# A change to a kernel

A Trainium2 kernel in raw Bass. Each change is traced through the code before it is run; then its result is given, and at the end why.

## The inputs

From the reference program:

~~~python
kernel_name = 'mk_vit_tower_d1_tok_img256_r4_4801e3'
~~~

The reference program's inputs, by name, type and shape:

~~~text
x: float32 [4, 1, 224, 224]
L0_tok_pe_w: float32 [64, 1, 4, 4]
L0_tok_pe_b: float32 [64]
L0_tok_pe_ng: float32 [64]
L0_tok_pe_nb: float32 [64]
L0_tok_n1g: float32 [2, 64]
L0_tok_n1b: float32 [2, 64]
L0_tok_qkv_w: float32 [2, 192, 64]
L0_tok_qkv_b: float32 [2, 192]
L0_tok_rpb: float32 [2, 169, 8]
L0_tok_proj_w: float32 [2, 64, 64]
L0_tok_proj_b: float32 [2, 64]
L0_tok_n2g: float32 [2, 64]
L0_tok_n2b: float32 [2, 64]
L0_tok_w1: float32 [2, 256, 64]
L0_tok_b1: float32 [2, 256]
L0_tok_w2: float32 [2, 64, 256]
L0_tok_b2: float32 [2, 64]
L0_attn_ln1_g: float32 [64]
L0_attn_ln1_b: float32 [64]
L0_attn_qkv_w: float32 [64, 192]
L0_attn_qkv_b: float32 [192]
L0_attn_bias_table: float32 [1023]
L0_attn_scale: float32 []
L0_attn_proj_w: float32 [64, 64]
L0_attn_proj_b: float32 [64]
L0_attn_ln2_g: float32 [64]
L0_attn_ln2_b: float32 [64]
L0_ffn_gamma: float32 [64]
L0_ffn_beta: float32 [64]
L0_ffn_Wr: float32 [64, 8]
L0_ffn_br: float32 [8]
L0_ffn_W1: float32 [8, 64, 128]
L0_ffn_b1: float32 [8, 128]
L0_ffn_W2: float32 [8, 128, 64]
L0_ffn_b2: float32 [8, 64]
~~~

## The kernel

This version passes the check below. Parts that the changes do not touch are left out, as marked.

~~~python
import concourse.bass as bass
from concourse import mybir
from contextlib import ExitStack
F32 = mybir.dt.float32
BF16 = mybir.dt.bfloat16
U32 = mybir.dt.uint32
ALU = mybir.AluOpType
ACT = mybir.ActivationFunctionType
AX = mybir.AxisListType.X
B, HW, C = 4, 56, 64
PAIRS = B // 2
TP = 2 * HW
GW = 8
GROUPS = HW // GW
HALF = GW // 2 * TP
WS, NH, HD = 7, 8, 8
WN = WS * WS
NW = HW // WS
SHIFT = WS // 2
SCALE = HD ** -0.5
SLOT = 64
# ... lines 22 to 29 left out
AK = 96
E, HID = 8, 128
# ... lines 32 to 45 left out
SIGNALS = {
# ... lines 47 to 90 left out
    "outputs_ready": "TensorE: a chunk's outputs",
    "outputs_staged": "GpSimd: a group's outputs are in the projection's buffer",
    "patchT_ready": "VectorE: transposed patches are in SBUF",
# ... lines 94 to 100 stand in the diff
    "qk_ready": "TensorE: a chunk's queries and keys",
    "queries_evacuated": "ScalarE: a chunk's queries are in SBUF",
    "queries_split": "VectorE: a query tile's low part",
# ... lines 104 to 128 left out
def build(nc, img, out, d):
    d["dens"] = nc.dram_tensor("dens", (B * N,), F32).ap()
    ctx = ExitStack()
    with ctx:
        def sb(name, shape, dt=F32):
            return ctx.enter_context(nc.sbuf_tensor(name, shape, dt))
# ... lines 135 to 137 left out
            def at(self, n):
                return n + self.past
        on = {name: Signal(name) for name in (*LOADS, *SIGNALS)}
        def ended(**counts):
            for name, n in counts.items():
                on[name].past += n
# ... lines 144 to 149 left out
        ident = sb("ident", [128, 128])
# ... lines 151 to 157 left out
        bank = [ctx.enter_context(nc.psum_tensor(f"bank{i}", [128, 512], F32)) for i in range(8)]
        def col(name, p0=0, p1=C):
            return cols[p0:p1, COLS.index(name):COLS.index(name) + 1]
# ... lines 161 to 200 left out
            e.wait_ge(on["evacuated"].sem, on["evacuated"].at(2 * n))
# ... lines 202 to 225 left out
        with ExitStack() as part:
# ... lines 227 to 243 left out
                    e.memset(neghalf[:], -0.5).then_inc(on["cleared"].sem, 1)
                    e.memset(px[:, :, :, 4 * HW:], 0.0).then_inc(on["cleared"].sem, 1)
                    e.memset(xr[:, PAIRS * HW:, :], 0.0).then_inc(on["cleared"].sem, 1)
                    e.wait_ge(on["cleared"].sem, on["cleared"].at(3))
                    def body(n, p, w, p1, w1):
                        norm_gpsimd(e, n)
                        e.wait_ge(on["normalised"].sem, on["normalised"].at(n + 1))
                        e.tensor_tensor(gained[:], normed[:, p], row("peg"), ALU.mult).then_inc(on["gain_applied"].sem, 1)
                        e.wait_ge(on["gain_applied"].sem, on["gain_applied"].at(n + 1))
                        e.tensor_tensor(group(p, w), gained[:], row("pen"), ALU.add).then_inc(on["embedded"].sem, 1)
                        e.wait_ge(on["embedded"].sem, on["embedded"].at(n + 1))
# ... lines 255 to 259 left out
                    e.wait_ge(on["cleared"].sem, on["cleared"].at(3))
# ... lines 261 to 291 left out
                    def body(n, p, w, p1, w1):
                        e.wait_ge(on["conv_biased"].sem, on["conv_biased"].at(n))
                        convolve(n + 1, p1)
                    loop_groups(e, body)
            G = PAIRS * GROUPS
# ... lines 297 to 300 left out
        def swin_block(l):
            shift = SHIFT * l
            with ExitStack() as part:
                def psb(name, shape, dt=F32):
                    return part.enter_context(nc.sbuf_tensor(f"{name}_{l}", shape, dt))
                yo = psb("yo", [128, B, YW, YH])
                ywin = psb("ywin", [C + 1, 2, NW, SLOT])
                qwin = psb("qwin", [C + WN, 2, NW, SLOT])
# ... lines 309 to 339 stand in the diff
                    @block.vector
                    def _(e):
                        norm_centre(e, group(0, 0), 0, 0)
                        def body(n, p, w, p1, w1):
                            norm_variance(e, n)
                            e.nop(nofuse=True)
                            norm_centre(e, group(p1, w1), p1, n + 1)
                            norm_scale(e, p, n, freed=(on["transposed"], 2 * n))
# ... lines 348 to 352 left out
                    def _(e):
                        e.wait_ge(on["cleared"].sem, on["cleared"].at(6))
                        norm_scalar(e, 0, 0)
                        def body(n, p, w, p1, w1):
                            norm_scalar(e, p1, n + 1)
                            for half in range(2):
                                e.wait_ge(on["transposed"].sem, on["transposed"].at(2 * n + half + 1))
                                e.nop(nofuse=True)
                                e.activation(yo[0:C, 2 * p:2 * p + 2, bass.ds(w + 4 * half, 4), 0:HW]
                                                  .rearrange("c b w h -> c w b h"),
                                                  bank[half][0:C, 0:HALF].rearrange("c (w b h) -> c w b h", w=4, b=2),
# ... lines 364 to 370 stand in the diff
                            to = kbd[C:C + WN, k, s]
                            m = (2 if w_edge else 0) if s == NW - 1 else 1 if w_edge else None
# ... lines 373 to 391 left out
                def windows(w_from, w_to):
                    chunks, pairs = (w_to - w_from) * B, (w_to - w_from) * B * 4
                    def tokens(b, w):
                        return yo[:, b, bass.ds(WS * w + shift, WS), shift:shift + HW].rearrange("c w (s r) -> c s w r", r=WS)
                    def slots(ap):
# ... lines 397 to 434 stand in the diff
                                    last = e.matmul(S[g % 2][64 * a:64 * a + 64, 0:NH * WN], qwin[:, k, s],
# ... lines 436 to 450 stand in the diff
                                        s = 2 * g + a
                                        last = e.matmul(O[32 * hp:32 * hp + 32, s * SLOT:(s + 1) * SLOT], vbd[:, k, s, hp],
                                                        pT[:, g % 2, 128 * hp + 64 * a:128 * hp + 64 * a + 64],
# ... lines 454 to 478 stand in the diff
                            e.nop(nofuse=True).then_inc(on["probs_evacuated"].sem, 2)
                            def head(n, b, w, k):
                                e.wait_ge(on["qk_ready"].sem, on["qk_ready"].at(n + 1))
                                e.activation(qwin[0:C, k].rearrange("c s t -> c (s t)"), QK[0:C, :], ACT.Identity,
                                                  scale=SCALE, bias=qbias[:, l:l + 1]).then_inc(on["queries_evacuated"].sem, 1)
                                e.wait_ge(on["keys_by_head"].sem, on["keys_by_head"].at(n))
                                e.activation(ksb[:].rearrange("c s t -> c (s t)"), QK[C:128, :], ACT.Identity,
# ... lines 486 to 514 stand in the diff
                            def shift_scores(n, g):
                                e.wait_ge(on["scores_ready"].sem, on["scores_ready"].at(4 * n + g + 1))
# ... lines 517 to 541 stand in the diff
                        @block.vector
                        def _(e):
                            bias_rows(e, True)
                            e.wait_ge(on["bias_set"].sem, on["bias_set"].at(2 * NW))
# ... lines 546 to 560 left out
                            e.wait_ge(on["outputs_evacuated"].sem, on["outputs_evacuated"].at(n))
# ... lines 562 to 566 left out
                            last.then_inc(on["outputs_ready"].sem, 1)
                            e.wait_ge(on["outputs_evacuated"].sem, on["outputs_evacuated"].at(n + 1))
# ... lines 569 to 575 left out
                        def body(n, p, w, p1, w1):
                            e.wait_ge(on["outputs_ready"].sem, on["outputs_ready"].at(n + 1))
                            e.copy(ysb[0:C, p], bank[2 * p][0:C, 0:HALF])
                            e.copy(ysb[C:, p], bank[2 * p + 1][0:C, 0:HALF]).then_inc(on["outputs_evacuated"].sem, 1)
# ... lines 580 to 582 left out
                        def body(n, p, w, p1, w1):
                            e.wait_ge(on["projected"].sem, on["projected"].at(n + 1))
                            e.nop(nofuse=True)
                            halves = group(p, w).rearrange("t (h w) c -> t h w c", h=2)
                            e.tensor_tensor(halves, halves, bank[4 + p][0:TP, :].rearrange("t (w h c) -> t h w c", h=2, c=C),
                                            ALU.add).then_inc(on["residual_added"].sem, 1)
                        loop_groups(e, body)
                G = 2 * GROUPS
                ended(outputs_ready=G, outputs_evacuated=G, projected=G, residual_added=G)
            with ExitStack() as part:
                def psb(name, shape, dt=F32):
                    return part.enter_context(nc.sbuf_tensor(f"{name}_{l}", shape, dt))
                y = psb("mlp_in", [AK, GW, TP])
                hid = psb("mlp_hid", [128, 2, GW, TP])
                ysb = psb("mlp_out", [128, HALF])
                w1, w2 = psb("w1", [AK, 2 * HID]), psb("w2", [128, 2, C])
# ... lines 599 to 601 left out
                        e.dma_start(w1[:], d["w1"][:, l]).then_inc(on["mlp_weights_loaded"].sem, 16)
# ... lines 603 to 606 left out
                        e.memset(y[C:AK], 0.0).then_inc(on["cleared"].sem, 1)
                        e.wait_ge(on["cleared"].sem, on["cleared"].at(1))
# ... lines 609 to 612 left out
                        def body(n, p, w, p1, w1_):
                            norm_squares(e, p, n + 2)
                            norm_gpsimd(e, n + 2)
# ... lines 616 to 631 left out
                        def evacuate_tokens(n):
                            for half in range(2):
                                e.wait_ge(on["transposed"].sem, on["transposed"].at(2 * n + half + 1))
                                e.activation(y[0:C, 4 * half:4 * half + 4].rearrange("c w t -> c (w t)"), bank[half][0:C, 0:HALF],
                                                  ACT.Identity, scale=col(f"n2g{l}"), bias=col(f"n2b{l}")).then_inc(on["evacuated"].sem, 1)
# ... lines 637 to 644 left out
                        def body(n, p, w, p1, w1_):
                            evacuate_tokens(n + 1)
                            e.wait_ge(on["outputs_ready"].sem, on["outputs_ready"].at(n + 1))
                            e.activation(ysb[:], bank[6][:, 0:HALF], ACT.Identity, bias=col(f"b2{l}", 0, 128)
                                         ).then_inc(on["outputs_evacuated"].sem, 1)
                            gelus(n + 1)
# ... lines 651 to 656 left out
                                e.wait_ge(on["evacuated"].sem, on["evacuated"].at(2 * n + half + 1))
# ... lines 658 to 662 left out
                        e.wait_ge(on["cleared"].sem, on["cleared"].at(1))
# ... lines 664 to 668 left out
                            e.wait_ge(on["outputs_evacuated"].sem, on["outputs_evacuated"].at(n))
# ... lines 670 to 674 left out
                            last.then_inc(on["outputs_ready"].sem, 1)
                            hidden(n + 1)
                            e.wait_ge(on["outputs_evacuated"].sem, on["outputs_evacuated"].at(n + 1))
# ... lines 678 to 682 left out
                G = 2 * GROUPS
# ... lines 684 to 688 left out
        with ExitStack() as part:
            def psb(name, shape, dt=F32):
                return part.enter_context(nc.sbuf_tensor(name, shape, dt))
# ... lines 692 to 720 left out
                        e.dma_start(to[:], bass.AP(src.tensor, 0, [[1, TP], [1, to.shape[1]]])).then_inc(on["tables_loaded"].sem, 16)
                    e.dma_start(flip[:], d["flip"]).then_inc(on["tables_loaded"].sem, 16)
                    e.wait_ge(on["tables_loaded"].sem, on["tables_loaded"].at(16 * 9))
# ... lines 724 to 727 left out
                        e.memset(a, v).then_inc(on["cleared"].sem, 1)
                        e.wait_ge(on["cleared"].sem, on["cleared"].at(i + 1))
# ... lines 730 to 734 left out
                        e.tensor_scalar(t[:, at], bank[2 + i % 2][0:TP, 0:at.stop - at.start], col("last", 0, TP), None,
                                             ALU.subtract).then_inc(on["bias_set"].sem, 1)
                    norm_centre(e, group(0, 0), 0, 0)
                    def body(n, p, w, p1, w1):
                        norm_variance(e, n, weight=1 + EPS, extra=EPS ** 2)
                        e.nop(nofuse=True)
                        norm_centre(e, group(p1, w1), p1, n + 1)
                        norm_scale(e, p, n, freed=(on["transposed"], 2 * n))
# ... lines 743 to 746 left out
                    e.wait_ge(on["tables_loaded"].sem, on["tables_loaded"].at(16 * 9))
# ... lines 748 to 766 left out
            S, M, X, O = bank[0:4], bank[4:6], bank[6], bank[7]
# ... lines 768 to 792 left out
                            e.wait_ge(on["denominators_read"].sem, on["denominators_read"].at(b * QT + q + 1))
# ... lines 794 to 804 left out
                        e.wait_ge(on["denominators_ready"].sem, on["denominators_ready"].at(Q))
# ... lines 806 to 837 left out
                                e.wait_ge(on["keys_evacuated"].sem, on["keys_evacuated"].at(QT * b + t - 3))
# ... lines 839 to 851 left out
                            last.then_inc(on["values_ready"].sem, 1)
                            if g == 0:
                                e.wait_ge(on["denominators_read"].sem, on["denominators_read"].at(b * QT))
                                query(b, 0, b * QT)
                        e.wait_ge(on["keys_evacuated"].sem, on["keys_evacuated"].at(QT * b + QT))
# ... lines 857 to 862 left out
                    def scores(U, t):
                        e.wait_ge(on["attn_exponentials"].sem, on["attn_exponentials"].at(U + t + 1))
                        e.matmul(S[t % 4][0:TP, 0:HALF], kst[:, TP * t:TP * (t + 1)], qst[:], start=True, stop=True
                                 ).then_inc(on["attn_scored"].sem, 1)
# ... lines 867 to 872 left out
                        last.then_inc(on["denominators_ready"].sem, 1)
# ... lines 874 to 903 left out
                                    e.wait_ge(on["denominators_read"].sem, on["denominators_read"].at(Q))
# ... lines 905 to 919 left out
                        e.wait_ge(on["denominators_ready"].sem, on["denominators_ready"].at(Q + 1))
                        e.wait_ge(on["row_free"].sem, on["row_free"].at(Q))
                        e.copy(denrow[:], X[0:1, 0:HALF]).then_inc(on["denominators_read"].sem, 1)
# ... lines 923 to 933 left out
                                e.wait_ge(on["values_ready"].sem, on["values_ready"].at(4 * b + t - 2))
# ... lines 935 to 979 left out
                        e.tensor_reduce(out=rmx[:], in_=tmx[:], axis=AX, op=ALU.max).then_inc(on["maxima_ready"].sem, 1)
                        e.wait_ge(on["maxima_ready"].sem, on["maxima_ready"].at(Q + 1))
# ... lines 982 to 986 left out
                        e.wait_ge(on["values_ready"].sem, on["values_ready"].at(4 * b))
# ... lines 988 to 993 left out
                                                   ).then_inc(on["keys_evacuated"].sem, 1)
# ... lines 995 to 1014 left out
                                e.wait_ge(on["denominators_ready"].sem, on["denominators_ready"].at(Q))
# ... lines 1016 to 1039 left out
            ended(tokens_staged=B, values_ready=4 * B, values_evacuated=4 * B, keys_ready=Q, keys_evacuated=Q, keys_rounded=Q,
                  query_ready=Q, query_rounded=Q, queries_split=Q, tile_scored=u, tile_maximum=u + 2, tile_biased=12 * late,
                  maxima_ready=Q, row_maximum=Q, maximum_moved=Q, maximum_set=Q, query_set=Q, attn_scored=u,
# ... lines 1043 to 1048 left out
            rden = psb("attn_rden", [TP, PAIRS * HW])
            gained = psb("attn_gained", [TP, GW, C])
            with nc.Block() as block:
# ... lines 1052 to 1057 left out
                                        ).then_inc(on["tables_loaded"].sem, 16)
# ... lines 1059 to 1061 left out
                        e.wait_ge(on["outputs_evacuated"].sem, on["outputs_evacuated"].at(n))
# ... lines 1063 to 1067 left out
                        last.then_inc(on["outputs_ready"].sem, 1)
                        e.wait_ge(on["outputs_evacuated"].sem, on["outputs_evacuated"].at(n + 1))
                        e.wait_ge(on["outputs_normalised"].sem, on["outputs_normalised"].at(n))
# ... lines 1071 to 1076 left out
                    def body(n, p, w, p1, w1):
                        e.wait_ge(on["outputs_ready"].sem, on["outputs_ready"].at(n + 1))
                        e.copy(ysb[0:C, p], bank[2 * p][0:C, 0:HALF])
                        e.copy(ysb[C:, p], bank[2 * p + 1][0:C, 0:HALF]).then_inc(on["outputs_evacuated"].sem, 1)
                        norm_scalar(e, p, n)
# ... lines 1082 to 1084 left out
                    e.wait_ge(on["tables_loaded"].sem, on["tables_loaded"].at(16 * B))
# ... lines 1086 to 1095 left out
                                        .broadcast_to([TP, 2, 4, C]), ALU.mult).then_inc(on["outputs_normalised"].sem, 1)
# ... lines 1097 to 1101 left out
                    def body(n, p, w, p1, w1):
                        norm_variance(e, n)
                        if p1 is not None:
                            take(n + 1, p1, w1)
                        norm_scale(e, p, n, freed=(on["gain_applied"], n))
                    loop_but_last(e, body)
                @block.gpsimd
                def _(e):
                    def body(n, p, w, p1, w1):
# ... lines 1111 to 1117 left out
                        e.tensor_tensor(group(p, w), group(p, w), gained[:], ALU.add).then_inc(on["residual_added"].sem, 1)
                        e.wait_ge(on["residual_added"].sem, on["residual_added"].at(n + 1))
                    loop_groups(e, body)
            G = 2 * GROUPS
            norm_ended(G, G)
            ended(outputs_ready=G, outputs_evacuated=G, gain_applied=G, output_ready=G, residual_added=G, projected=G,
                  tables_loaded=16 * B, weights_scaled=2, outputs_normalised=G, projection_biased=G)
        with ExitStack() as part:
            def psb(name, shape, dt=F32):
# ... lines 1127 to 1133 stand in the diff
            atf = psb("atf", [TP, GW, 2])
            lead, tanh = psb("lead", [TP, GW]), psb("tanh", [TP, GW])
            share = psb("share", [TP, 2, GW])
            one = psb("one", [TP, 2, GW, E])
            gate = psb("gate", [TP, 2, GW, E])
            ysb = psb("ysb", [128, 2, E // 2, HALF])
# ... lines 1140 to 1145 stand in the diff
                def _(e):
                    for to, src in ((wr, d["wr"]), (ew1, d["ew1"]), (ew2, d["ew2"]),
                                    (eb2, d["eb2"]),
                                    (number, d["number"].unsqueeze(0).broadcast_to([TP, E]))):
                        e.dma_start(to[:], src).then_inc(on["tables_loaded"].sem, 16)
                    e.wait_ge(on["tables_loaded"].sem, on["tables_loaded"].at(16 * 5))
# ... lines 1152 to 1159 left out
                    def body(n, p, w, p1, w1):
                        norm_squares(e, p1, n + 1)
                        norm_gpsimd(e, n + 1)
                        e.wait_ge(on["mixed"].sem, on["mixed"].at(GW * (n + 1)))
                        e.nop(nofuse=True)
                        e.tensor_tensor(group(p, w), group(p, w), mix[:, p], ALU.add).then_inc(on["residual_added"].sem, 1)
                    loop_groups(e, body)
                @block.vector
                def _(e):
# ... lines 1169 to 1171 left out
                    def body(n, p, w, p1, w1):
# ... lines 1173 to 1213 left out
                        for x in range(GW):
# ... lines 1215 to 1217 left out
                            e.tensor_reduce(out=mix[:, p, x], in_=yw[:, x % 2].rearrange("t (e c) -> t c e", e=E), axis=AX,
                                                 op=ALU.add).then_inc(on["mixed"].sem, 1)
                    loop_groups(e, body)
# ... lines 1221 to 1257 stand in the diff
                        e.wait_ge(on["expert_gelu"].sem, on["expert_gelu"].at(2 * E * n + 2 * k + 4))
                        e.wait_ge(on["outputs_evacuated"].sem, on["outputs_evacuated"].at(E * n + k))
# ... lines 1260 to 1262 left out
                        last.then_inc(on["outputs_ready"].sem, 1)
                    def by_token(n, x):
                        e.wait_ge(on["outputs_evacuated"].sem, on["outputs_evacuated"].at(E * n + (4 if x < 4 else 8)))
                        e.wait_ge(on["expert_weighted"].sem, on["expert_weighted"].at(GW * n + x + 1))
                        for j in range(E // 2):
# ... lines 1268 to 1290 stand in the diff
            ended(tables_loaded=16 * 5, ones_set=2, transposed=2 * G + 2, evacuated=2 * G + 2)
        with nc.Block() as block:
# ... lines 1293 to 1299 left out
def layouts(i):
    import numpy as np
    t = {k: np.asarray(v) for k, v in i.items()}
    T = lambda k: t["L0_tok_" + k]
# ... lines 1304 to 1329 left out
    c, r = np.divmod(np.arange(WN), WS)
    rel = (r[:, None] - r[None, :] + WS - 1) * (2 * WS - 1) + c[:, None] - c[None, :] + WS - 1
# ... lines 1332 to 1341 stand in the diff
        heads[HD * h:HD * (h + 1), h] = 1
    vmask[0:64, 0:8] = 1
    vmask[64:128, 8:16] = 1
# ... lines 1345 to 1347 left out
    x = {"cols": cols, "rows": rows, "ident": np.eye(128, dtype=f), "pew": pew.reshape(128, GW * C),
         "wqk": T("qkv_w")[:, 0:2 * C].transpose(2, 0, 1), "wv": wv, "pw": pw.reshape(128, BLOCKS, C),
# ... lines 1350 to 1356 stand in the diff
         "ext": ext, "flip": np.eye(TP, dtype=f)[::-1], "bias2": np.stack([A("qkv_b")[C:2 * C], A("qkv_b")[0:C]], 1), "extq": extq, "number": np.arange(E, dtype=f)}
    return x
# ... lines 1359 to 1369 left out
~~~

## The check

Each version is built for the chip and then run in the instruction-level simulator with its race detector on. The run must end, and the outputs must be finite and agree with the reference within bounds. A version can fail by a data race, a semaphore race, a deadlock, NaN or inf, wrong values, a read of memory that it has not written, or a refusal by the build. The simulator fills memory that was never written with NaN and refuses most reads of bytes that still belong to an earlier tile. The race detector takes semaphore waits and drains, with what follows from them, as order. Queue order serves between TensorE's matmuls and transposes, except in the row-tile case below; on another engine it does not order a compute instruction's write after an earlier compute instruction's read, whatever the distance. It also counts as data races, when nothing orders them, two engines on one PSUM bank and 32-partition quadrant, reads included; two matmuls from different row tiles of one tiling mode into one bank and quadrant; and two Pool instructions in which different Q7 cores both read or both write the same 16 partitions, the cores being counted from each operand's start partition. A wait on an engine's compute instruction covers its earlier compute instructions. Most reads of SBUF or PSUM bytes last written under another tensor's name are refused, padding included.

## Change 1, to the kernel above

~~~diff
--- before.py
+++ after.py
@@ -94,7 +94,10 @@
     "patches_ready": "VectorE: a group's pixels by patch",
     "patches_transposed": "TensorE: a group's patches, transposed",
     "probs_evacuated": "ScalarE: transposed exponentials are in SBUF",
-    "probs_transposed": "TensorE: exponentials, transposed",
+    "exponentials_summed": "VectorE: their sums for a pair of windows",
+    "sums_inverted": "VectorE: the sums' reciprocals",
+    "probs_normalised": "VectorE: a pair of windows' softmax",
+    "probs_transposed": "TensorE: the softmax, transposed",
     "projected": "TensorE: a group's projection",
     "projection_biased": "VectorE: a group's projection with its bias",
     "qbias_ready": "VectorE: the scaled query biases",
@@ -309,31 +312,30 @@
                 ksb = psb("ksb", [C, NW, SLOT])
                 kbd = psb("kbd", [C + WN, 2, NW, NH, WN])
                 vbd = psb("vbd", [128, 2, NW, HP, 32])
-                P = psb("P", [128, 2, NH, SLOT])
+                P = psb("P", [128, 4, NH, SLOT])
                 pT = psb("pT", [128, 2, 512])
                 mx = psb("mx", [128, 2, NH])
-                osb = psb("osb", [128, 512])
-                rden = psb("rden", [128, 512])
-                sel, heads, vmask = psb("sel", [128, 128]), psb("heads", [C, NH]), psb("vmask", [128, 16])
+                total = psb("total", [128, 2, 2, NH])
+                heads, vmask = psb("heads", [C, NH]), psb("vmask", [128, 16])
                 rpb = psb("rpb", [C + WN, NH, WN])
                 masks = psb("masks", [C + WN, 3, WN])
                 with nc.Block() as block:
                     @block.sync
                     def _(e):
-                        for to, src in ((sel[:], d["sel"]), (heads[:], d["heads"]), (vmask[:], d["vmask"]),
+                        for to, src in ((heads[:], d["heads"]), (vmask[:], d["vmask"]),
                                         (rpb[C:C + WN], d["rpb"][:, l]), (masks[C:C + WN], d["masks"])):
                             e.dma_start(to, src).then_inc(on["tables_loaded"].sem, 16)
                         for k in range(2):
                             for s in range(NW):
                                 e.dma_start(qwin[C:C + WN, k, s, 0:WN], d["ident"][0:WN, 0:WN]).then_inc(on["tables_loaded"].sem, 16)
-                        e.wait_ge(on["tables_loaded"].sem, on["tables_loaded"].at(16 * (5 + 2 * NW)))
+                        e.wait_ge(on["tables_loaded"].sem, on["tables_loaded"].at(16 * (4 + 2 * NW)))
                     @block.gpsimd
                     def _(e):
                         for i, a in enumerate((ywin[0:C], qwin[:, :, :, WN:], P[:], vbd[:], yo[0:C, :, HW:, :],
                                                yo[0:C, :, 0:HW, HW:])):
                             e.memset(a, 0.0).then_inc(on["cleared"].sem, 1)
                             e.wait_ge(on["cleared"].sem, on["cleared"].at(i + 1))
-                        for i, a in enumerate((ywin[C:C + 1], vbd[0:C, :, :, :, 16:17], vbd[C:128, :, :, :, 17:18])):
+                        for i, a in enumerate((ywin[C:C + 1], vbd[0:C, :, :, :, 16:17])):
                             e.memset(a, 1.0).then_inc(on["ones_set"].sem, 1)
                             e.wait_ge(on["ones_set"].sem, on["ones_set"].at(i + 1))
                         loop_groups(e, lambda n, p, w, p1, w1: norm_gpsimd(e, n))
@@ -364,7 +366,7 @@
                                                   ACT.Identity, scale=col(f"n1g{l}"), bias=col(f"n1b{l}")).then_inc(on["evacuated"].sem, 1)
                         loop_groups(e, body)
                 norm_ended(2 * GROUPS, 2 * GROUPS + 1)
-                ended(transposed=4 * GROUPS, evacuated=4 * GROUPS, tables_loaded=16 * (5 + 2 * NW), cleared=6, ones_set=3)
+                ended(transposed=4 * GROUPS, evacuated=4 * GROUPS, tables_loaded=16 * (4 + 2 * NW), cleared=6, ones_set=2)
                 def bias_rows(e, w_edge):
                     for k in range(2):
                         for s in range(NW):
@@ -397,38 +399,49 @@
                         return ap[:, :, 0:WN].rearrange("c s (w r) -> c s w r", w=WS)
                     def loop_chunks(e, head, main):
                         head(0, 0, w_from, 0)
+                        head(1, 1, w_from, 1)
+                        main(None)
                         with e.Fori(w_from, w_to) as i:
                             for b in range(B):
                                 n = (i - w_from) * B + b
-                                main(n, b, i, b % 2, lambda: head(n + 1, (b + 1) % B, i + (b + 1) // B, (b + 1) % 2))
-                    QK, V, S, T, O, D = bank[0], bank[1], (bank[2], bank[3]), (bank[4], bank[5]), bank[6], bank[7]
+                                main((n, b, i, b % 2), (n + 2, (b + 2) % B, i + (b + 2) // B, b % 2))
+                    QK, V, S, T, O = bank[0], bank[1], (bank[2], bank[3]), (bank[4], bank[5]), bank[6]
                     with nc.Block() as block:
                         @block.gpsimd
                         def _(e):
                             def head(n, b, w, k):
-                                e.wait_ge(on["keys_evacuated"].sem, on["keys_evacuated"].at(n))
+                                if not (isinstance(n, int) and n < 2):
+                                    e.wait_ge(on["values_ready"].sem, on["values_ready"].at(n - 1))
                                 e.nop(nofuse=True)
                                 e.tensor_copy(slots(ywin[0:C, k]), tokens(b, w)[0:C]).then_inc(on["windows_staged"].sem, 1)
                                 e.wait_ge(on["keys_evacuated"].sem, on["keys_evacuated"].at(n + 1))
                                 e.tensor_tensor(kbd[0:C, k], ksb[:, :, 0:WN].unsqueeze(2).broadcast_to([C, NW, NH, WN]),
                                                      heads[:].unsqueeze(1).unsqueeze(3).broadcast_to([C, NW, NH, WN]),
                                                      ALU.mult).then_inc(on["keys_by_head"].sem, 1)
-                            loop_chunks(e, head, lambda n, b, w, k, ahead: ahead())
+                            def main(now, then=None):
+                                if now:
+                                    head(*then)
+                            loop_chunks(e, head, main)
                         @block.tensor
                         def _(e):
-                            e.nop(nofuse=True).then_inc(on["probs_transposed"].sem, 1)
-                            def head(n, b, w, k):
+                            e.nop(nofuse=True).then_inc(on["probs_transposed"].sem, 4)
+                            def head_keys(n, b, w, k):
                                 e.wait_ge(on["windows_staged"].sem, on["windows_staged"].at(n + 1))
                                 e.wait_ge(on["keys_evacuated"].sem, on["keys_evacuated"].at(n))
                                 e.matmul(QK[:, :], wqk[:, l], ywin[0:C, k].rearrange("c s t -> c (s t)"),
                                               start=True, stop=True).then_inc(on["qk_ready"].sem, 1)
+                            def head_values(n, b, w, k):
                                 e.wait_ge(on["values_by_head"].sem, on["values_by_head"].at(n))
                                 for s in range(NW):
                                     for half in range(2):
                                         last = e.matmul(V[64 * half:64 * half + 64, s * C:(s + 1) * C], ywin[:, k, s],
                                                         wv[:, l], start=True, stop=True)
                                 last.then_inc(on["values_ready"].sem, 1)
+                            def head(*chunk):
+                                head_keys(*chunk)
+                                head_values(*chunk)
                             def scores(n, g, k):
+                                e.wait_ge(on["keys_by_head"].sem, on["keys_by_head"].at(n + 1))
                                 e.wait_ge(on["shifted"].sem, on["shifted"].at(4 * n + g + 1))
                                 for a in range(2):
                                     s = 2 * g + a
@@ -436,15 +449,16 @@
                                                     kbd[:, k, s].rearrange("c h t -> c (h t)"), start=True, stop=True)
                                 last.then_inc(on["scores_ready"].sem, 1)
                             def transposes(n, g):
-                                e.wait_ge(on["exponentials_ready"].sem, on["exponentials_ready"].at(4 * n + g + 1))
+                                e.wait_ge(on["probs_normalised"].sem, on["probs_normalised"].at(4 * n + g + 1))
                                 e.wait_ge(on["probs_evacuated"].sem, on["probs_evacuated"].at(4 * n + g + 1))
                                 for hp in range(HP):
                                     last = e.transpose(T[g % 2][:, 128 * hp:128 * hp + 128],
-                                                       P[:, g % 2, 2 * hp:2 * hp + 2].rearrange("q h t -> q (h t)"), ident[:])
+                                                       P[:, g, 2 * hp:2 * hp + 2].rearrange("q h t -> q (h t)"), ident[:])
                                 last.then_inc(on["probs_transposed"].sem, 1)
                             def weighted(n, g, k):
                                 e.wait_ge(on["probs_evacuated"].sem, on["probs_evacuated"].at(4 * n + g + 3))
                                 if g == 0:
+                                    e.wait_ge(on["values_by_head"].sem, on["values_by_head"].at(n + 1))
                                     e.wait_ge(on["outputs_evacuated"].sem, on["outputs_evacuated"].at(n))
                                 for a in range(2):
                                     for hp in range(HP):
@@ -454,25 +468,26 @@
                                                         start=True, stop=True)
                                 if g == 3:
                                     last.then_inc(on["outputs_ready"].sem, 1)
-                            def main(n, b, w, k, ahead):
-                                e.wait_ge(on["keys_by_head"].sem, on["keys_by_head"].at(n + 1))
-                                scores(n, 0, k)
-                                ahead()
-                                scores(n, 1, k)
+                            def main(now, then=None):
+                                if not now:
+                                    scores(0, 0, 0)
+                                    scores(0, 1, 0)
+                                    return
+                                n, b, w, k = now
+                                scores(n, 2, k)
                                 transposes(n, 0)
-                                scores(n, 2, k)
-                                e.wait_ge(on["values_by_head"].sem, on["values_by_head"].at(n + 1))
+                                scores(n, 3, k)
                                 weighted(n, 0, k)
                                 transposes(n, 1)
-                                scores(n, 3, k)
+                                head_keys(*then)
+                                scores(n + 1, 0, 1 - k)
                                 weighted(n, 1, k)
                                 transposes(n, 2)
+                                scores(n + 1, 1, 1 - k)
                                 weighted(n, 2, k)
                                 transposes(n, 3)
+                                head_values(*then)
                                 weighted(n, 3, k)
-                                e.wait_ge(on["outputs_evacuated"].sem, on["outputs_evacuated"].at(n + 1))
-                                e.wait_ge(on["denominators_read"].sem, on["denominators_read"].at(n))
-                                e.matmul(D[:, :], sel[:], osb[:], start=True, stop=True).then_inc(on["denominators_ready"].sem, 1)
                             loop_chunks(e, head, main)
                         @block.scalar
                         def _(e):
@@ -486,29 +501,36 @@
                                                   bias=col(f"kb{l}")).then_inc(on["keys_evacuated"].sem, 1)
                             def exponentials(n, g):
                                 e.wait_ge(on["shifted"].sem, on["shifted"].at(4 * n + g + 3))
-                                e.activation(P[:, g % 2, :, 0:WN], P[:, g % 2, :, 0:WN], ACT.Exp).then_inc(on["exponentials_ready"].sem, 1)
+                                e.activation(P[:, g, :, 0:WN], P[:, g, :, 0:WN], ACT.Exp).then_inc(on["exponentials_ready"].sem, 1)
                             def evacuate(n, g):
-                                e.wait_ge(on["probs_transposed"].sem, on["probs_transposed"].at(4 * n + g + 2))
+                                e.wait_ge(on["probs_transposed"].sem, on["probs_transposed"].at(4 * n + g + 5))
                                 e.copy(pT[:, g % 2], T[g % 2][:, :]).then_inc(on["probs_evacuated"].sem, 1)
-                            def main(n, b, w, k, ahead):
-                                exponentials(n, 0)
-                                ahead()
-                                exponentials(n, 1)
+                            def main(now, then=None):
+                                if not now:
+                                    exponentials(0, 0)
+                                    exponentials(0, 1)
+                                    return
+                                n, b, w, k = now
+                                exponentials(n, 2)
                                 evacuate(n, 0)
-                                exponentials(n, 2)
+                                exponentials(n, 3)
                                 evacuate(n, 1)
-                                exponentials(n, 3)
+                                head(*then)
+                                exponentials(n + 1, 0)
                                 evacuate(n, 2)
+                                exponentials(n + 1, 1)
                                 evacuate(n, 3)
                                 e.wait_ge(on["outputs_ready"].sem, on["outputs_ready"].at(n + 1))
-                                e.wait_ge(on["outputs_normalised"].sem, on["outputs_normalised"].at(n))
-                                e.copy(osb[:], O[:, :]).then_inc(on["outputs_evacuated"].sem, 1)
+                                e.nop(nofuse=True)
+                                e.copy(tokens(b, w), slots(O[:].rearrange("c (s t) -> c s t", s=NW))).then_inc(on["outputs_evacuated"].sem, 1)
                             loop_chunks(e, head, main)
                         @block.vector
                         def _(e):
                             e.nop(nofuse=True).then_inc(on["shifted"].sem, 2)
                             def head(n, b, w, k):
                                 e.wait_ge(on["values_ready"].sem, on["values_ready"].at(n + 1))
+                                if not (isinstance(n, int) and n < 2):
+                                    e.wait_ge(on["outputs_ready"].sem, on["outputs_ready"].at(n - 1))
                                 e.tensor_tensor(vbd[:, k, :, :, 0:16].rearrange("t s h c -> t (s h) c"),
                                                      V[:, :].rearrange("t (x c) -> t x c", c=16),
                                                      vmask[:].unsqueeze(1).broadcast_to([128, NW * HP, 16]), ALU.mult).then_inc(on["values_by_head"].sem, 1)
@@ -517,25 +539,40 @@
                                 sc = S[g % 2][:, 0:NH * WN].rearrange("q (h t) -> q h t", h=NH)
                                 e.tensor_reduce(out=mx[:, g % 2], in_=sc, axis=AX, op=ALU.max).then_inc(on["maxima_ready"].sem, 1)
                                 e.wait_ge(on["maxima_ready"].sem, on["maxima_ready"].at(4 * n + g + 1))
-                                e.wait_ge(on["probs_transposed"].sem, on["probs_transposed"].at(4 * n + g))
-                                e.tensor_tensor(P[:, g % 2, :, 0:WN], sc,
+                                e.wait_ge(on["probs_transposed"].sem, on["probs_transposed"].at(4 * n + g + 1))
+                                e.tensor_tensor(P[:, g, :, 0:WN], sc,
                                                      mx[:, g % 2].unsqueeze(2).broadcast_to([128, NH, WN]), ALU.subtract).then_inc(on["shifted"].sem, 1)
-                            def main(n, b, w, k, ahead):
-                                shift_scores(n, 0)
-                                ahead()
-                                for g in range(1, 4):
-                                    shift_scores(n, g)
-                                e.wait_ge(on["denominators_ready"].sem, on["denominators_ready"].at(n + 1))
-                                e.reciprocal(rden[:], D[:, :]).then_inc(on["denominators_read"].sem, 1)
-                                e.wait_ge(on["denominators_read"].sem, on["denominators_read"].at(n + 1))
-                                e.tensor_tensor(tokens(b, w), slots(osb[:].rearrange("c (s t) -> c s t", s=NW)),
-                                                     slots(rden[:].rearrange("c (s t) -> c s t", s=NW)), ALU.mult).then_inc(on["outputs_normalised"].sem, 1)
+                            def normalise(n, g):
+                                v = 4 * n + g
+                                e.wait_ge(on["exponentials_ready"].sem, on["exponentials_ready"].at(v + 1))
+                                e.tensor_reduce(out=total[:, g % 2, 0], in_=P[:, g, :, 0:WN], axis=AX, op=ALU.add).then_inc(on["exponentials_summed"].sem, 1)
+                                e.wait_ge(on["exponentials_summed"].sem, on["exponentials_summed"].at(v + 1))
+                                e.reciprocal(total[:, g % 2, 1], total[:, g % 2, 0]).then_inc(on["sums_inverted"].sem, 1)
+                                e.wait_ge(on["sums_inverted"].sem, on["sums_inverted"].at(v + 1))
+                                e.tensor_tensor(P[:, g, :, 0:WN], P[:, g, :, 0:WN],
+                                                total[:, g % 2, 1].unsqueeze(2).broadcast_to([128, NH, WN]), ALU.mult).then_inc(on["probs_normalised"].sem, 1)
+                            def main(now, then=None):
+                                if not now:
+                                    shift_scores(0, 0)
+                                    shift_scores(0, 1)
+                                    normalise(0, 0)
+                                    return
+                                n, b, w, k = now
+                                shift_scores(n, 2)
+                                normalise(n, 1)
+                                shift_scores(n, 3)
+                                normalise(n, 2)
+                                shift_scores(n + 1, 0)
+                                normalise(n, 3)
+                                shift_scores(n + 1, 1)
+                                normalise(n + 1, 0)
+                                head(*then)
                             loop_chunks(e, head, main)
-                    h, g = chunks + 1, pairs
+                    h, g = chunks + 2, pairs
                     ended(windows_staged=h, keys_evacuated=h, keys_by_head=h, qk_ready=h, values_ready=h, values_by_head=h,
-                          queries_evacuated=h, shifted=g + 2, scores_ready=g, exponentials_ready=g, probs_evacuated=g + 2,
-                          probs_transposed=g + 1, maxima_ready=g, outputs_evacuated=chunks, outputs_ready=chunks,
-                          denominators_ready=chunks, denominators_read=chunks, outputs_normalised=chunks)
+                          queries_evacuated=h, shifted=g + 4, scores_ready=g + 2, exponentials_ready=g + 2, probs_evacuated=g + 2,
+                          probs_transposed=g + 4, maxima_ready=g + 2, outputs_evacuated=chunks, outputs_ready=chunks,
+                          exponentials_summed=g + 1, sums_inverted=g + 1, probs_normalised=g + 1)
                 windows(0, NW - 1 if shift else NW)
                 if shift:
                     with nc.Block() as block:
@@ -1127,7 +1164,7 @@
                 return part.enter_context(nc.sbuf_tensor(name, shape, dt))
             wr, ew1, ew2 = psb("wr", [AK, E]), psb("ew1", [AK, E, HID]), psb("ew2", [HID, E, C])
             eb2, number = psb("eb2", [128, E // 2]), psb("number", [TP, E])
-            xn = psb("xn", [AK, GW, TP])
+            xn = psb("xn", [AK, 2, GW, TP])
             hid = psb("ehid", [HID, 2, E, HALF])
             lg, top = psb("lg", [TP, GW, E]), psb("top", [TP, GW, E])
             at = psb("at", [TP, GW, E], U32)
@@ -1140,6 +1177,8 @@
             yw = psb("yw", [TP, 2, E * C])
             mix = psb("mix", [TP, 2, GW, C])
             STEPS = 8
+            HEAD = 4
+            NEXT_AT = 13
             TANH_AT = 5
             with nc.Block() as block:
                 @block.sync
@@ -1221,37 +1260,46 @@
                 @block.scalar
                 def _(e):
                     e.nop(nofuse=True).then_inc(on["expert_gelu"].sem, 2)
-                    def evacuate_tokens(n):
+                    def evacuate_tokens(n, p):
                         for half in range(2):
                             e.wait_ge(on["transposed"].sem, on["transposed"].at(2 * n + half + 1))
-                            e.activation(xn[0:C, 4 * half:4 * half + 4].rearrange("c w t -> c (w t)"), bank[half][0:C, 0:HALF],
+                            e.activation(xn[0:C, p, 4 * half:4 * half + 4].rearrange("c w t -> c (w t)"), bank[half][0:C, 0:HALF],
                                               ACT.Identity, scale=col("fg"), bias=col("fb")).then_inc(on["evacuated"].sem, 1)
                     def evacuate_outputs(n, k):
                         e.wait_ge(on["outputs_ready"].sem, on["outputs_ready"].at(E * n + k + 1))
                         e.activation(ysb[:, k // 4, k % 4], bank[5][:, 0:HALF], ACT.Identity, bias=eb2[:, k % 4:k % 4 + 1]
                                      ).then_inc(on["outputs_evacuated"].sem, 1)
-                    evacuate_tokens(0)
+                    def gelu(n, i):
+                        e.wait_ge(on["expert_hidden"].sem, on["expert_hidden"].at(2 * E * n + i + 1))
+                        e.activation(hid[:, i // E, i % E], bank[3 + i % 2][:, 0:HALF], ACT.Gelu,
+                                          bias=col(f"eb{i % E}", 0, 128)).then_inc(on["expert_gelu"].sem, 1)
+                    evacuate_tokens(0, 0)
+                    for i in range(HEAD):
+                        gelu(0, i)
                     def body(n, p, w, p1, w1):
-                        for i in range(2 * E):
-                            e.wait_ge(on["expert_hidden"].sem, on["expert_hidden"].at(2 * E * n + i + 1))
-                            e.activation(hid[:, i // E, i % E], bank[3 + i % 2][:, 0:HALF], ACT.Gelu,
-                                              bias=col(f"eb{i % E}", 0, 128)).then_inc(on["expert_gelu"].sem, 1)
-                            if i >= 3 and i % 2:
+                        for i in range(HEAD, 2 * E):
+                            gelu(n, i)
+                            if i == HEAD:
+                                evacuate_outputs(n, 0)
+                            if i % 2:
                                 evacuate_outputs(n, (i - 3) // 2)
                             if i == TANH_AT:
                                 e.wait_ge(on["lead_ready"].sem, on["lead_ready"].at(n + 1))
                                 e.activation(tanh[:], lead[:], ACT.Tanh, scale=0.5).then_inc(on["tanh_ready"].sem, 1)
-                        evacuate_tokens(n + 1)
+                            if i == NEXT_AT + 1:
+                                evacuate_tokens(n + 1, p1)
                         evacuate_outputs(n, E - 1)
+                        for i in range(HEAD):
+                            gelu(n + 1, i)
                     loop_groups(e, body)
                 @block.tensor
                 def _(e):
                     e.wait_ge(on["tables_loaded"].sem, on["tables_loaded"].at(16 * 5))
                     e.wait_ge(on["ones_set"].sem, on["ones_set"].at(2))
-                    def hidden(n, i):
+                    def hidden(n, p, i):
                         half, x = divmod(i, E)
                         e.wait_ge(on["expert_gelu"].sem, on["expert_gelu"].at(2 * E * n + i + 1))
-                        e.matmul(bank[3 + i % 2][:, 0:HALF], ew1[:, x], xn[:, 4 * half:4 * half + 4].rearrange("c w t -> c (w t)"),
+                        e.matmul(bank[3 + i % 2][:, 0:HALF], ew1[:, x], xn[:, p, 4 * half:4 * half + 4].rearrange("c w t -> c (w t)"),
                                  start=True, stop=True).then_inc(on["expert_hidden"].sem, 1)
                     def outputs(n, k):
                         half, j = divmod(k, E // 2)
@@ -1268,23 +1316,38 @@
                             last = e.transpose(bank[6 + x % 2][0:TP, 128 * j:128 * (j + 1)],
                                                ysb[:, x // 4, j, TP * (x % 4):TP * (x % 4 + 1)], ident[:])
                         last.then_inc(on["experts_done"].sem, 1)
-                    transpose_group(e, 0, 0)
-                    def body(n, p, w, p1, w1):
-                        e.wait_ge(on["evacuated"].sem, on["evacuated"].at(2 * n + 2))
+                    def logits(n, p):
                         e.wait_ge(on["lead_ready"].sem, on["lead_ready"].at(n))
                         for x in range(GW):
-                            last = e.matmul(bank[2][0:TP, E * x:E * (x + 1)], xn[:, x], wr[:], start=True, stop=True)
+                            last = e.matmul(bank[2][0:TP, E * x:E * (x + 1)], xn[:, p, x], wr[:], start=True, stop=True)
                         last.then_inc(on["gate_scored"].sem, 1)
-                        for i in range(2 * E):
-                            hidden(n, i)
-                            if i >= 3 and i % 2:
+                    transpose_group(e, 0, 0)
+                    e.wait_ge(on["evacuated"].sem, on["evacuated"].at(2))
+                    logits(0, 0)
+                    for i in range(HEAD):
+                        hidden(0, 0, i)
+                    def body(n, p, w, p1, w1):
+                        for i in range(HEAD, 2 * E):
+                            hidden(n, p, i)
+                            if i == HEAD:
+                                outputs(n, 0)
+                            if i % 2:
                                 outputs(n, (i - 3) // 2)
                             if i >= 12:
                                 by_token(n, i - 12)
-                        transpose_group(e, p1, n + 1)
+                            if i == NEXT_AT:
+                                transpose_group(e, p1, n + 1)
+                        e.wait_ge(on["evacuated"].sem, on["evacuated"].at(2 * n + 4))
+                        hidden(n + 1, p1, 0)
                         outputs(n, E - 1)
-                        for x in range(4, GW):
-                            by_token(n, x)
+                        hidden(n + 1, p1, 1)
+                        by_token(n, 4)
+                        hidden(n + 1, p1, 2)
+                        by_token(n, 5)
+                        logits(n + 1, p1)
+                        by_token(n, 6)
+                        hidden(n + 1, p1, 3)
+                        by_token(n, 7)
                     loop_groups(e, body)
             G = 2 * GROUPS
             norm_ended(G + 1, G + 1)
@@ -1332,10 +1395,6 @@
     edge = lambda x: (x >= WS - SHIFT).astype(int)
     masks = np.stack([np.where(g[:, None] != g[None, :], f(-100), f(0))
                       for g in (edge(r), edge(c), 2 * edge(r) + edge(c))], 1)
-    sel = np.zeros((128, 128), f)
-    for q in range(128):
-        hp, j = divmod(q, 32)
-        sel[32 * hp + (17 if 8 <= j < 16 or j == 17 else 16), q] = 1
     heads = np.zeros((C, NH), f)
     vmask = np.zeros((128, 16), f)
     for h in range(NH):
@@ -1350,7 +1409,7 @@
          "w1": np.concatenate([T("w1").transpose(2, 0, 1), np.zeros((AK - C, BLOCKS, 2 * HID), f)], 0), "w2": T("w2").transpose(2, 0, 1).reshape(2, 128, BLOCKS, C).transpose(1, 2, 0, 3),
          "awq": A("qkv_w")[:, 0:C], "awk": A("qkv_w")[:, C:2 * C],
          "awv": np.concatenate([A("qkv_w")[:, 2 * C:], A("qkv_b")[2 * C:][None]], 0), "awp": np.concatenate([A("proj_w")] * 2, 0),
-         "rpb": T("rpb")[:, rel].transpose(1, 0, 3, 2), "masks": masks, "sel": sel, "heads": heads, "vmask": vmask,
+         "rpb": T("rpb")[:, rel].transpose(1, 0, 3, 2), "masks": masks, "heads": heads, "vmask": vmask,
          "wr": np.concatenate([FF("Wr"), FF("br")[None], np.zeros((AK - C - 1, E), f)], 0),
          "ew1": np.concatenate([FF("W1").transpose(1, 0, 2), np.zeros((AK - C, E, HID), f)], 0),
          "ew2": FF("W2").transpose(1, 0, 2), "eb2": FF("b2").reshape(E // 2, 128).T,
~~~

### Trace

**Step 1. The hunks in order.**
- SIGNALS: three new names (`exponentials_summed`, `sums_inverted`, `probs_normalised`).
- Swin buffers: `P` goes from 2 to 4 slots and `total` is new; `osb`, `rden`, `sel` go. One table load and the ones memset of `vbd` column 17 go.
- `ended`: `tables_loaded` 4+2*NW, `ones_set=2`.
- `loop_chunks`: two heads ahead, then `main(None)`; bank 7 is dropped.
- GpSimd, TensorE, ScalarE, VectorE of `windows`: pipelined across chunks. Softmax is normalised in `P` before the transpose, and ScalarE copies `O` straight into `yo`.
- Counts at the end of `windows`.
- Experts: `xn` gets two slots; the first four hidden products, the logits and the transposes of group n+1 move into trip n.
- `layouts`: `sel` goes.

**Step 2. Tables and counts.** The sync loop now has `heads, vmask, rpb, masks`: 4 loads plus 2*NW, matching the wait and `ended`. Two ones memsets match `ones_set=2`. No printed line still names `sel`, `osb` or `rden`.

**Step 3. Does output row 17 matter?** Rows 32hp+16 and +17 formerly held sums that normalised to 1. Now row 16 is the sum of a normalised softmax, hence 1 (`vbd[0:C, ..., 16:17]` is 1 and padding columns of `P` are 0), while row 17 is 0. The layout of `pw` is left out, so which row carries the bias is unseen; no printed line uses row 17.

**Step 4. P's slots.** With v = 4n+g, shift v waits `probs_transposed` ≥ v+1. The nop gives 4, so v-3 transposes are done, index v-4 included: the previous user of slot g. Evacuation waits v+5, which is v+1 transposes. For v=0 the waits are 1 and 5: right. Transposes wait `probs_normalised` v+1, and T's bank waits `probs_evacuated` v+1 with a start of 2, so index v-2 is read. Does evacuation overwrite `pT` still being read by weighted v-2? TensorE issues transposes v after weighted v-1, so the wait on transposes v covers it.

**Step 5. VectorE's own hazards.** `total[..,0]` is read by reciprocal v only after `exponentials_summed` v+1; the multiply follows `sums_inverted` v+1. Reduce v overwrites what reciprocal v-2 read, but `sums_inverted` v-1 was waited for. Reciprocal v overwrites what multiply v-2 read; the wait on reduce v covers that earlier instruction. `mx[g%2]` is rewritten by reduce v, after `scores_ready` v+1, and that score waited `shifted` v+1, hence shift v-2. Ordered. The sums cannot be 0, since each maximum contributes exp(0)=1; padded query rows are finite too.

**Step 6. Are ywin, qwin, kbd, vbd reused too early?** Head m writes slot m%2.
- `ywin`: waits `values_ready` m-1, so chunk m-2's values are done, its keys being issued before them.
- `qwin` and `kbd`: ScalarE's head waits `qk_ready` m+1. `head_keys(n+2)` stands after `scores(n, 3, k)`, so chunk n's scores are complete. `kbd` follows through `keys_evacuated`.
- `ksb`: ScalarE waits `keys_by_head` at m.
- `vbd`: waits `outputs_ready` m-1, chunk m-2's last weighted product.
- `scores` waits `keys_by_head` n+1, which rests on key evacuation, after the query evacuation on ScalarE.

**Step 7. Cycle check, trip 0.** TensorE's prologue: keys 0, values 0, keys 1 (after ScalarE head 0), values 1 (after VectorE head 0), scores 0 and 1. VectorE shifts 0 and 1 and normalises 0. Scores 2 needs shifted 3, that is shift 0. Scores 3 needs shift 1. Weighted 0 needs evacuation 0, after exponentials 2, after shift 2, after scores 2. `head_keys(2)` needs staging 2, after `values_ready` 1. Scores 4 needs shift 2 and `keys_by_head` 2. Evacuation 2 follows exponentials 4, shift 4, scores 4, all issued before weighted 2. Transposes 3 needs normalise 3, after shift 4. Evacuation 3 needs exponentials 5, shift 5, scores 5, issued before weighted 2. `head_values(2)` needs `values_by_head` 2, from the prologue; VectorE's head 2 then waits `outputs_ready` 1, from weighted 3. No edge points back. A middle trip repeats this.

**Step 8. Last trip.** Heads chunks and chunks+1 read window `w_to` for b=0 and 1, where formerly only b=0 was read. `yo[0:C, :, HW:, :]` is cleared for every b, so b=1 is written; the width YW is unseen but is the same row span. Totals: shifted 2+pairs+2, scores, exponentials and maxima pairs+2, sums pairs+1, transposes 4+pairs, heads chunks+2: all match `ended`.

**Step 9. The copy into yo.** `O` is written in all 128 rows and 512 columns, guarded by `outputs_ready` and `outputs_evacuated`. The copy has dims 128×8×7×7 on both sides, ScalarE may read PSUM, and a nop precedes the register-addressed access. Can it meet GpSimd's reads? They are at chunk n+2, image (b+2)%4, other bytes. Chunk n's own staging precedes its `qk_ready`, which ScalarE waited for.

**Step 10. Experts, hid and banks.** Trip n issues hidden 4..15, outputs 0 at i=4, then 1..6 at odd i from 5, and 7 at the end; ScalarE evacuates in the same order. Hidden i waits `expert_gelu` 16n+i+1, start 2, so gelu i-2. At i=5 outputs 1 waits evacuation 0, after gelu 4, after hidden 4: issued. At i=13 TensorE issues the transposes, hidden 14 and 15, outputs 6; ScalarE runs gelu 14, `evacuate_tokens`, gelu 15, evacuation 6. TensorE's `evacuated` 2n+4 wait therefore ends. Hidden(n+1, 2) needs gelu(n+1, 0), after evacuation 7, from outputs 7, issued earlier. Gelu(n+1, 0..3) overwrites `hid` only after hidden(n+1, .), behind outputs(n, 0) and (n, 1). `ysb` is rewritten after outputs(n+1, 0), behind `by_token(n, 7)`.

**Step 11. Does the early transpose wait on later work?** VectorE's normalisation lies in left-out lines ahead of its `for x in range(GW)` mixing loop, so it does not need later tokens. Gating needs tanh, at i=5, and logits from trip n-1. GpSimd's n+1 norm precedes its wait for `mixed`. `xn[p1]` was last read by group n-1's products (p alternating), all before the transposes of n+1. Logits n+1 waits `lead_ready` n+1 for bank 2. Padding rows of `xn` are set in left-out lines, awaited by `ones_set` 2.

**Step 12. Space.** `P` adds 4096 bytes and `total` 128, against 4608 removed; `xn` adds 3584 bytes in a part whose printed buffers are near 70 KiB. Small.

**Step 13. Weighing.** No fault was found. The riskiest new access is VectorE's shift into `P` slot g for the next chunk, closed by `on["probs_transposed"].at(4 * n + g + 1)` with the start of 4. What remains open is unseen: the bias row of `pw` and the `xn` memsets. The forecast is a pass.

Verdict before the run: it passes the check (chance of passing: 87 in 100).

### Result

The version passed the check.

## Why change 1 passed

A near version failed with a data race:

~~~text
RaceCondition: Single-core race (core 0)
READ(vbd_1) without proper synchronization with prior op WRITE(vbd_1) which is DVE instruction #1784, but this READ is only synchronized with DVE instructions through #1780.
Prior Instruction I-4578 : DVE TensorTensor wait:S[values_ready]>=68 out=[dt.float32@vbd_1_set:[[2048, 128], [32, 32], [1, 16]]] in=[dt.float32@bank1_set:[[512, 128], [1, 512]], dt.float32@vmask_1_set:[[16, 128], [0, 32], [1, 16]]] op=AluOpType.mult  update:S[values_by_head]++1
[cut]
~~~

From that version to this one:

~~~diff
--- before.py
+++ after.py
@@ -411,5 +411,5 @@
                         def _(e):
                             def head(n, b, w, k):
-                                if not isinstance(n, int):
+                                if not (isinstance(n, int) and n < 2):
                                     e.wait_ge(on["values_ready"].sem, on["values_ready"].at(n - 1))
                                 e.nop(nofuse=True)
@@ -530,5 +530,5 @@
                             def head(n, b, w, k):
                                 e.wait_ge(on["values_ready"].sem, on["values_ready"].at(n + 1))
-                                if not isinstance(n, int):
+                                if not (isinstance(n, int) and n < 2):
                                     e.wait_ge(on["outputs_ready"].sem, on["outputs_ready"].at(n - 1))
                                 e.tensor_tensor(vbd[:, k, :, :, 0:16].rearrange("t s h c -> t (s h) c"),
~~~

The easiest place to break was VectorE rewriting a `vbd` slot two chunks ahead. TensorE issues `head_values(*then)` before `weighted(n, 3, k)`, so `head` waiting on `values_ready` is ordered after weighted 0 to 2 of chunk n but not after weighted 3. What closes it is `e.wait_ge(on["outputs_ready"].sem, on["outputs_ready"].at(n - 1))`. This version skips that wait only for integer n below 2, the prologue heads, which have no earlier reader in that call.

The near version skipped it for every integer n. Its message names a write of `vbd_1` waiting `values_ready` >= 68. Earlier calls end 34 and 30, and the signal itself starts at 1, so 65 is past and n is 2. The call is then the last, one-window call, where the loop index is presumably a plain integer; that call is not printed.

Head 2 writes slot 0, so the reader is likely weighted(0, 3). After `shift_scores(1, 1)` come three instructions of `normalise(1, 0)`, then head 2: #1780 and #1784. Weighted(0, 3) waits evacuation 3, which follows `exponentials(n + 1, 1)` and so that shift, which matches the message's #1780. The rule, a read ordered against a write by waits, comes from the check and the message.

On a chip. No chip run of this version is shown, and a pass in the simulator leaves that open.

The trace in hindsight. Step 6 decided it: "`vbd`: waits `outputs_ready` m-1, chunk m-2's last weighted product" names the wait that the near version lacked. It did not examine the guard on that wait, which skips it for n of 0 and 1 and differs in the near version; the same guard on GpSimd's `values_ready` wait differs too, but the message does not name it.

Step 12's "near 70 KiB" is off: the printed expert buffers add up to 66,576 bytes, about 65 KiB. The other counts recompute correctly, among them `P` +4096, 4608 removed, and the pipeline totals.

Steps 3, 8 and 11 rested on left-out lines (the layout of `pw`, the width YW, VectorE's order and the `xn` memsets); the pass settles them for the simulator. Step 13 ranked the `P` slot as riskiest, but the near version broke at `vbd`.

Three smaller statements were wrong without changing the forecast. Step 1 says that the transposes of group n+1 move into trip n; they were already at the end of that trip and only move earlier in it. Step 2 says that no printed line still names `rden`; the later attention part has its own `rden = psb("attn_rden", [TP, PAIRS * HW])`, a different buffer. Step 9 places GpSimd's reads at chunk n+2 only; staging of chunk n+3 can also run before ScalarE's copy of chunk n, but it reads image (b+3)%4, so the bytes still differ.

To carry over. When a software pipeline rewrites a double-buffered slot ahead, check which heads a guard exempts from the wait on the old reader, including a short loop whose index may be a plain integer, and whether another wait covers the last reader.
